# A change to a kernel

A Trainium2 kernel in Tile for eight cores. Each change is traced through the code before it is run; then its result is given, and at the end why.

## The inputs

From the reference program:

~~~python
kernel_name = 'mk_xattn_ffn_d1_seqx_r4_4917d7'
~~~

The reference program's inputs, by name, type and shape, before any split over the cores:

~~~text
x: bfloat16 [16, 256, 256]
ctx_768: bfloat16 [16, 256, 192]
L0_xattn_w_q: bfloat16 [256, 1024]
L0_xattn_w_k: bfloat16 [192, 1024]
L0_xattn_w_v: bfloat16 [192, 1024]
L0_xattn_w_o: bfloat16 [1024, 256]
L0_xattn_b_o: bfloat16 [256]
L0_ffn_router_w: bfloat16 [256, 8]
L0_ffn_router_b: bfloat16 [8]
L0_ffn_w1: bfloat16 [8, 256, 1024]
L0_ffn_b1: bfloat16 [8, 1024]
L0_ffn_w2: bfloat16 [8, 1024, 256]
L0_ffn_b2: bfloat16 [8, 256]
~~~

## The kernel

This version passes the check below.

~~~python
import concourse.bass as bass
from concourse import mybir
from concourse.alu_op_type import AluOpType as A
from concourse.bass import IndirectOffsetOnAxis
from concourse.libnrt import PhysicalAddress
from concourse.replica_groups import get_dma_mask_from_physical, logical_to_physical_core_id
AF = mybir.ActivationFunctionType
AX = mybir.AxisListType
BF = mybir.dt.bfloat16
F32 = mybir.dt.float32
F16 = mybir.dt.float16
U32 = mybir.dt.uint32
CORES = ("core_a", "core_b", "hbm")
NT = 4
NSL = 5
EPS = 1e-5
BIG = 65536.0
LIMIT = 1e15
EXT = 272
CR = 1.5 * 2.0 ** 30
def input_shard_spec():
    return {
        "x": (CORES, None, None),
        "ctx_768": (CORES, None, None),
        "L0_ffn_w1": (CORES, None, None),
        "L0_ffn_b1": (CORES, None),
        "L0_ffn_w2": (CORES, None, None),
        "L0_ffn_b2": (CORES, None),
    }
def kernel(tc, ins, outs):
    nc = tc.nc
    out = outs[0]
    V, S, P, T = nc.vector, nc.scalar, nc.gpsimd, nc.tensor
    with (
        tc.sbuf_pool(name="const", bufs=1) as cp,
        tc.sbuf_pool(name="work", bufs=2) as wp,
        tc.sbuf_pool(name="prob", bufs=4) as pp,
        tc.sbuf_pool(name="safe", bufs=1) as sp,
        tc.psum_pool(name="ps_s", bufs=2) as ps_s,
        tc.psum_pool(name="ps_o", bufs=1) as ps_o,
        tc.psum_pool(name="ps_m", bufs=2) as ps_m,
        tc.tile_pool(name="dram", bufs=1, space=bass.MemoryType.DRAM) as dp,
    ):
        def load(eng, name, shape, src, dt=BF):
            t = cp.tile(shape, dt, name=name)
            eng.dma_start(out=t[:], in_=src)
            return t
        x_src = ins["x"].rearrange("b (t p) d -> p b t d", p=128)
        c_src = ins["ctx_768"].rearrange("b (t p) d -> p b t d", p=128)
        wk_src, wv_src = ins["L0_xattn_w_k"], ins["L0_xattn_w_v"]
        wq_src = ins["L0_xattn_w_q"].rearrange("(k p) n -> p k n", p=128)
        xt = [cp.tile([128, 2, 256], BF, name=f"xt{b}") for b in range(2)]
        ctx = [cp.tile([128, 2, 256], BF, name=f"ctx{b}") for b in range(2)]
        wk = cp.tile([128, 2, 1024], BF, name="wk")
        wv = cp.tile([128, 2, 1024], BF, name="wv")
        wq = cp.tile([128, 2, 1024], BF, name="wq")
        sl = [slice(h * 512, (h + 1) * 512) for h in range(2)]
        def load_wk(eng, h):
            eng.dma_start(out=wk[:, 0, sl[h]], in_=wk_src[0:128, sl[h]])
            eng.dma_start(out=wk[0:64, 1, sl[h]], in_=wk_src[128:192, sl[h]])
        def load_wv(eng, h):
            eng.dma_start(out=wv[64:128, 1, sl[h]], in_=wv_src[128:192, sl[h]])
        nc.sync.dma_start(out=xt[0][:], in_=x_src[:, 0])
        nc.scalar.dma_start(out=ctx[0][:, :, 0:192], in_=c_src[:, 0])
        load_wk(nc.sync, 0)
        nc.scalar.dma_start(out=wv[:, 0, sl[0]], in_=wv_src[0:128, sl[0]])
        nc.sync.dma_start(out=wq[:, :, sl[0]], in_=wq_src[:, :, sl[0]])
        load_wv(nc.sync, 0)
        nc.sync.dma_start(out=xt[1][:], in_=x_src[:, 1])
        nc.sync.dma_start(out=wv[:, 0, sl[1]], in_=wv_src[0:128, sl[1]])
        load_wv(nc.sync, 1)
        nc.sync.dma_start(out=ctx[1][:, :, 0:192], in_=c_src[:, 1])
        nc.sync.dma_start(out=ctx[1][:, :, 192:256], in_=c_src[:, 1, :, 128:192])
        load_wk(nc.sync, 1)
        nc.sync.dma_start(out=wq[:, :, sl[1]], in_=wq_src[:, :, sl[1]])
        S.preload_act_table_set("natural_log_exp_and_others")
        epst = cp.tile([128, 1], F32, name="epst")
        V.memset(epst[:], EPS)
        onesb = cp.tile([128, 128], BF, name="onesb")
        V.memset(onesb[:], 1.0)
        ident = cp.tile([128, 128], BF, name="ident")
        mhalf = cp.tile([128, 1], F32, name="mhalf")
        rw = cp.tile([128, 2, 9], BF, name="rw")
        ET = mybir.EngineType
        with tc.manual_schedule(engines={ET.Pool}):
            P.affine_select(out=ident[:], in_=onesb[:], pattern=[[-1, 128]], compare_op=A.is_equal,
                            fill=0.0, base=0, channel_multiplier=1)
            P.memset(mhalf[:], -0.5)
            P.memset(rw[:, :, 8:9], 1.0)
            P.tensor_copy(ctx[0][:, :, 192:256], ctx[0][:, :, 128:192])
        bo = load(nc.sync, "bo", [128, 256], ins["L0_xattn_b_o"][None, :].broadcast_to([128, 256]))
        nc.sync.dma_start(out=rw[:, :, 0:8], in_=ins["L0_ffn_router_w"].rearrange("(k p) n -> p k n", p=128))
        boc = load(nc.sync, "boc", [128, 2], ins["L0_xattn_b_o"].rearrange("(k p) -> p k", p=128))
        rb = load(nc.sync, "rb", [128, 8], ins["L0_ffn_router_b"][None, :].broadcast_to([128, 8]))
        wo = cp.tile([128, 8, EXT], BF, name="wo")
        nc.sync.dma_start(out=wo[:, :, 0:256], in_=ins["L0_xattn_w_o"].rearrange("(k p) n -> p k n", p=128))
        wmine = load(nc.sync, "wmine", [128, 256], ins["L0_xattn_w_o"][bass.ds(nc.sync.partition_id() * 128, 128), :])
        b1 = load(nc.sync, "b1", [128, 8], ins["L0_ffn_b1"].rearrange("o (m p) -> p (o m)", p=128))
        b2 = load(nc.sync, "b2", [128, 256], ins["L0_ffn_b2"].broadcast_to([128, 256]))
        w1 = load(nc.sync, "w1", [128, 2, 1024], ins["L0_ffn_w1"].rearrange("o (k p) n -> p (o k) n", p=128))
        w2 = load(nc.sync, "w2", [128, 8, 256], ins["L0_ffn_w2"].rearrange("o (k p) n -> p (o k) n", p=128))
        def konst(name, shape, dt, pattern, base, cm):
            t = cp.tile(shape, dt, name=name)
            P.iota(t[:], pattern=pattern, base=base, channel_multiplier=cm, allow_small_or_imprecise_dtypes=True)
            return t
        mones = cp.tile([128, 128], BF, name="mones")
        P.memset(mones[:], -1.0)
        ntri = cp.tile([128, 128], BF, name="ntri")
        P.affine_select(out=ntri[:], in_=mones[:], pattern=[[-1, 128]], compare_op=A.is_gt,
                        fill=0.0, base=0, channel_multiplier=1)
        P.affine_select(out=ntri[:], in_=ntri[:], pattern=[[-1, 128]], compare_op=A.not_equal,
                        fill=-BIG, base=0, channel_multiplier=1)
        iota1 = konst("iota1", [128, 128, 8], F16, [[1, 128], [0, 8]], 1, 0)
        iotac = konst("iotac", [128, NSL, 32], F16, [[1, NSL], [0, 32]], 0, 0)
        kinds = cp.tile([128, 8, NT], F16, name="kinds")
        for j, base in ((0, -2048), (2, 1)):
            P.iota(kinds[:, :, j:j + 2], pattern=[[128, 8], [1024, 2]], base=base, channel_multiplier=1, allow_small_or_imprecise_dtypes=True)
        ones32 = cp.tile([128, 32], F32, name="ones32")
        P.memset(ones32[:], 1.0)
        xs = cp.tile([128, NSL, 256], BF, name="xs")
        Yb = dp.tile([4096, 256], BF, name="Yb")
        xb = cp.tile([128, NT, EXT], F32, name="xb")
        P.memset(xb[:, :, 264:EXT], 0.0)
        def residual(b):
            P.tensor_tensor(xb[:, 2 * b:2 * b + 2, 0:256], xt[b][:], bo[:, None, :].broadcast_to([128, 2, 256]), A.add)
        b1f = cp.tile([128, 8], F32, name="b1f")
        bocb = cp.tile([128, 2, 128], BF, name="bocb")
        def biases():
            P.tensor_copy(bocb[:], boc[:, :, None].broadcast_to([128, 2, 128]))
            P.tensor_copy(b1f[:], b1[:])
        def zero_Y():
            zero = cp.tile([128, 1024], F32, name="zero")
            P.memset(zero[:], 0.0)
            for i in range(4):
                nc.sync.dma_start(out=Yb[i * 1024:(i + 1) * 1024, :].rearrange("(p f) d -> p (f d)", p=128), in_=zero[:].bitcast(BF))
        zero_Y()
        tiles = {}
        def kept(nm, shape):
            if nm not in tiles:
                tiles[nm] = cp.tile(shape, F32, name=nm)
            return tiles[nm]
        def ln_stats(src, js, nm):
            n = len(js)
            st = kept("st" + nm, [128, n, 6])
            mv = kept("mv" + nm, [128, n, 2])
            for i, j in enumerate(js):
                V.bn_stats(st[:, i, :], src[:, j, 0:256])
            for i, j in enumerate(js):
                V.bn_aggr(mv[:, i, :], st[:, i, :])
            rs = kept("rs" + nm, [128, n])
            if nm in ("x0", "r1"):
                lv = kept("lv" + nm, [128, n])
                S.activation(lv[:], mv[:, :, 1], AF.Ln, bias=epst[:])
                S.activation(rs[:], lv[:], AF.Exp, scale=-0.5)
            else:
                P.tensor_tensor(rs[:], mv[:, :, 1], epst[:].broadcast_to([128, n]), A.add)
                P.tensor_tensor(rs[:], rs[:], mhalf[:].broadcast_to([128, n]), A.pow)
            return mv, rs
        cT = [cp.tile([128, 2, 256], BF, name=f"cT{b}") for b in range(2)]
        xT = [cp.tile([128, 2, 256], BF, name=f"xT{b}") for b in range(2)]
        def ctx_T(b):
            pc = ps_m.tile([128, 2, 256], BF, name="pc", tag="m")
            for k in range(2):
                for j in range(2):
                    T.transpose(pc[:, k, j * 128:(j + 1) * 128], ctx[b][:, j, k * 128:(k + 1) * 128], ident[:])
            (S.copy if b == 0 else V.tensor_copy)(cT[b][:], pc[:])
        def norm_x(b, st):
            mv, rs = st
            xh = cp.tile([128, 2, 256], BF, name=f"xh{b}")
            for j in range(2):
                V.tensor_scalar(xh[:, j, :], xt[b][:, j, :], mv[:, j, 0:1], rs[:, j:j + 1], A.subtract, A.mult)
            return xh
        def x_T(b, xh):
            pc = ps_m.tile([128, 2, 256], BF, name="pc", tag="m")
            for k in range(2):
                for j in range(2):
                    T.transpose(pc[:, k, j * 128:(j + 1) * 128], xh[:, j, k * 128:(k + 1) * 128], ident[:])
            V.tensor_copy(xT[b][:], pc[:])
        vv = cp.tile([128, NT, 1024], BF, name="vv")
        aT = cp.tile([128, 8, 512], BF, name="aT")
        ls = cp.tile([128, 2, 2, 256], F32, name="ls")
        def warm(n):
            ps = ps_s.tile([128, 2, 2, 256], F32, name="ps", tag="s")
            for _ in range(n):
                T.matmul(ps[:, 0, 0, 0:128], onesb[:], onesb[:], start=True, stop=True)
        def keep_warm(n):
            ps = ps_s.tile([128, 2, 2, 256], F32, name="ps", tag="s")
            for _ in range(n):
                T.matmul(ps[:, 0, 0, :], onesb[:], w1[:, 0, 0:256], start=True, stop=True)
        up, dn = slice(64, 128), slice(0, 64)
        def k_rest(pk, b, c):
            T.matmul(pk, wk[dn, 1, c], cT[b][dn, 1, :], start=True, stop=False)
        def k_main(pk, b, c):
            T.matmul(pk, wk[:, 0, c], cT[b][:, 0, :], start=False, stop=True)
        def q_all(pk, b, c):
            for k in range(2):
                T.matmul(pk, wq[:, k, c], xT[b][:, k, :], start=(k == 0), stop=(k == 1))
        def proj0(nm):
            pk = ps_s.tile([128, 2, 2, 256], F32, name="p0" + nm, tag="s")
            ts, cs = [], [slice(hp * 128, (hp + 1) * 128) for hp in range(2)]
            for hp in range(2):
                if nm == "q0":
                    q_all(pk[:, hp, 0, :], 0, cs[hp])
                else:
                    k_rest(pk[:, hp, 0, :], 0, cs[hp])
            if nm == "k0":
                for hp in range(2):
                    k_main(pk[:, hp, 0, :], 0, cs[hp])
            for hp in range(2):
                t = cp.tile([128, 256], BF, name=f"{nm}{hp}")
                (V.tensor_copy if nm == "q0" and hp == 0 else S.copy)(t[:], pk[:, hp, 0, :])
                ts.append(t[:])
            return ts
        def proj_qk(b, hp, pool, pk):
            c = bass.ds(hp * 128, 128)
            k_rest(pk[:, 0, :], b, c)
            k_main(pk[:, 0, :], b, c)
            q_all(pk[:, 1, :], b, c)
            kq = pool.tile([128, 2, 256], BF, name="kq")
            V.tensor_copy(kq[:], pk[:])
            return kq[:, 0, :], kq[:, 1, :]
        def project(j, h, b, hp):
            pv = ps_o.tile([128, 512], F32, name="pv", tag="o0")
            pks = [ps_m.tile([128, 2, 256], F32, name="pk", tag="m") for _ in range(2)]
            cs = [bass.ds((hp + i) * 128, 128) for i in range(2)]
            t = slice((j % 2) * 128, (j % 2 + 1) * 128)
            T.matmul(pv[:], cT[j // 2][up, 1, t], wv[up, 1, sl[h]], start=True, stop=False)
            for i in range(2):
                k_rest(pks[i][:, 0, :], b, cs[i])
            T.matmul(pv[:], cT[j // 2][:, 0, t], wv[:, 0, sl[h]], start=False, stop=True)
            V.tensor_copy(vv[:, j, h * 512:(h + 1) * 512], pv[:])
            kqs = []
            for i in range(2):
                k_main(pks[i][:, 0, :], b, cs[i])
                q_all(pks[i][:, 1, :], b, cs[i])
                kq = pp.tile([128, 2, 256], BF, name="kq")
                V.tensor_copy(kq[:], pks[i][:])
                kqs.append((kq[:, 0, :], kq[:, 1, :]))
            return kqs
        acc = cp.tile([128, 25], F32, name="acc")
        def scores(i, kq, presum=True):
            ps = ps_s.tile([128, 2, 2, 256], F32, name="ps", tag="s")
            for kt in range(2):
                for h in range(2):
                    r = slice(h * 64, (h + 1) * 64)
                    T.matmul(ps[:, h, kt, :], kq[0][r, kt * 128:(kt + 1) * 128], kq[1][r, :], start=True, stop=True)
            pT = pp.tile([128, 2, 2, 256], BF, name="pT")
            S.activation(pT[:].rearrange("p a b c -> p (a b c)"), ps[:].rearrange("p a b c -> p (a b c)"), AF.Exp, scale=0.125,
                         accum_out=acc[:, i:i + 1])
            if not presum:
                return pT, None
            pS = pp.tile([128, 2, 256], BF, name="pS")
            P.tensor_tensor(pS[:], pT[:, :, 0, :], pT[:, :, 1, :], A.add)
            return pT, pS
        def sums(s, pTs):
            su = ps_o.tile([128, 2, 256], F32, name="su", tag="o0") if s < 7 else ps_s.tile([128, 2, 256], F32, name="su7", tag="s")
            for i in range(2):
                if pTs[i][1] is None:
                    for kt in range(2):
                        for h in range(2):
                            T.matmul(su[h * 64:(h + 1) * 64, i, :], onesb[:, 0:64], pTs[i][0][:, h, kt, :],
                                     start=(kt == 0), stop=(kt == 1))
                else:
                    for h in range(2):
                        T.matmul(su[h * 64:(h + 1) * 64, i, :], onesb[:, 0:64], pTs[i][1][:, h, :], start=True, stop=True)
            return su
        def inverse(s, su):
            rc = wp.tile([128, 2, 256], F32, name="rc")
            parts = [slice(0, 2)] if s < 7 else [slice(0, 1), slice(1, 2)]
            for p in parts:
                S.activation(ls[:, s % 2, p, :], su[:, p], AF.Ln)
            for i, p in enumerate(parts):
                S.activation(rc[:, p], ls[:, s % 2, p, :], AF.Exp, scale=-1.0, accum_out=acc[:, 16 + s + i:17 + s + i])
            return rc, parts
        def values(s, pTs, inv):
            b, hp0 = divmod(2 * s, 8)
            rc, parts = inv
            av = ps_o.tile([128, 2, 256], F32, name="av", tag="o1") if s < 7 else ps_s.tile([128, 2, 256], F32, name="av7", tag="s")
            for i in range(2):
                for kt in range(2):
                    for h in range(2):
                        c = (2 * (hp0 + i) + h) * 64
                        T.matmul(av[h * 64:(h + 1) * 64, i, :], vv[:, 2 * b + kt, c:c + 64], pTs[i][0][:, h, kt, :],
                                 start=(kt == 0), stop=(kt == 1))
            def mult(i=0):
                p = parts[i]
                V.tensor_tensor(aT[:, hp0 + p.start:hp0 + p.stop, b * 256:(b + 1) * 256], av[:, p], rc[:, p], A.mult)
            return mult
        def count_safe():
            ok = cp.tile([128, 25], BF, name="ok")
            okb = cp.tile([128, 1], BF, name="okb")
            V.tensor_scalar(ok[:], acc[:], LIMIT, 0.0, A.is_lt, A.add, accum_out=okb[:])
            pk = ps_o.tile([128, 1], F32, name="pok", tag="o1")
            T.matmul(pk[0:1, :], onesb[:, 0:1], okb[:], start=True, stop=True)
            return pk
        cnt = cp.tile([1, 1], mybir.dt.int32, name="cnt")
        def is_unsafe():
            v = nc.values_load(cnt[0:1, 0:1], min_val=0, max_val=128 * 25)
            return v != 128 * 25
        def safe_attention(b):
            with tc.For_i(0, 8, 1) as hp:
                kq = proj_qk(b, hp, sp, ps_o.tile([128, 2, 256], F32, name="pks", tag="o0"))
                for h in range(2):
                    r = slice(h * 64, (h + 1) * 64)
                    ps = ps_o.tile([128, 2, 256], F32, name="pss", tag="o1")
                    for qt in range(2):
                        T.matmul(ps[:, qt, :], kq[1][r, qt * 128:(qt + 1) * 128], kq[0][r, :], start=True, stop=True)
                    nm = sp.tile([128, 2], F32, name="nm")
                    V.reduce_max(nm[:], ps[:], axis=AX.X)
                    V.tensor_scalar(nm[:], nm[:], -0.125, None, A.mult)
                    p = sp.tile([128, 2, 256], BF, name="psafe")
                    sm = sp.tile([128, 2], F32, name="smsafe")
                    for qt in range(2):
                        S.activation(p[:, qt, :], ps[:, qt, :], AF.Exp, scale=0.125, bias=nm[:, qt:qt + 1], accum_out=sm[:, qt:qt + 1])
                    V.reciprocal(sm[:], sm[:])
                    for qt in range(2):
                        V.tensor_scalar(p[:, qt, :], p[:, qt, :], sm[:, qt:qt + 1], None, A.mult)
                    pt = ps_o.tile([128, 2, 256], BF, name="ptsafe", tag="o0")
                    for kt in range(2):
                        for qt in range(2):
                            T.transpose(pt[:, kt, qt * 128:(qt + 1) * 128], p[:, qt, kt * 128:(kt + 1) * 128], ident[:])
                    pts = sp.tile([128, 2, 256], BF, name="ptss")
                    V.tensor_copy(pts[:], pt[:])
                    av = ps_o.tile([128, 256], F32, name="avsafe", tag="o1")
                    for kt in range(2):
                        T.matmul(av[:], vv[:, 2 * b + kt, bass.ds(hp * 128, 128)], pts[:, kt, :], start=(kt == 0), stop=(kt == 1))
                    V.tensor_copy(aT[r, bass.ds(hp, 1), b * 256:(b + 1) * 256], av[r, None, :])
        x2 = cp.tile([128, NT, EXT], F32, name="x2")
        hx = cp.tile([128, NT, 256], BF, name="hx")
        csn = cp.tile([128, 8], F32, name="csn")
        def xraw_T(b):
            pc = ps_m.tile([128, 2, 256], BF, name="pc", tag="m")
            for k in range(2):
                for j in range(2):
                    T.transpose(pc[:, k, j * 128:(j + 1) * 128], xt[b][:, j, k * 128:(k + 1) * 128], ident[:])
            xr = cp.tile([128, 2, 256], BF, name=f"xr{b}")
            S.copy(xr[:], pc[:])
            return xr
        G = cp.tile([128, 7, 9], F32, name="G")
        w8 = cp.tile([128, 6, 8], F32, name="w8")
        wrm = cp.tile([128, 16], BF, name="wrm")
        Wr = cp.tile([128, 8, 16], BF, name="Wr")
        woT = cp.tile([128, 2, 128], BF, name="woT")
        def wo_T():
            pc = ps_m.tile([128, 2, 128], BF, name="pc", tag="m")
            for k in range(2):
                T.transpose(pc[:, k, :], wmine[:, k * 128:(k + 1) * 128], ident[:])
            V.tensor_copy(woT[:], pc[:])
        def centred(i, n):
            P.tensor_tensor(w8[:, i:i + n, :], G[:, i:i + n, 8:9].broadcast_to([128, n, 8]), csn[:, None, :].broadcast_to([128, n, 8]), A.mult)
            P.tensor_tensor(w8[:, i:i + n, :], w8[:, i:i + n, :], G[:, i:i + n, 0:8], A.add)
        def router_rows():
            pb = ps_m.tile([128, 2, 9], F32, name="pb", tag="m")
            for k in range(2):
                T.matmul(pb[:, 0, :], woT[:, k, :], rw[:, k, :], start=(k == 0), stop=(k == 1))
            for k in range(2):
                T.matmul(pb[:, 1, :], onesb[:], rw[:, k, :], start=(k == 0), stop=(k == 1))
            V.tensor_copy(G[:, 5:7], pb[:])
            P.tensor_scalar(csn[:], G[:, 6, 0:8], -1.0 / 256, None, A.mult)
            centred(5, 1)
            P.tensor_copy(wrm[:, 0:8], w8[:, 5, :])
            P.tensor_tensor(wrm[:, 8:16], w8[:, 5, :], wrm[:, 0:8], A.subtract)
        def router_tokens(xrs):
            pb = ps_m.tile([128, 5, 9], F32, name="pb", tag="m")
            for j in range(NT):
                for k in range(2):
                    T.matmul(pb[:, j, :], xrs[j // 2][:, k, (j % 2) * 128:(j % 2 + 1) * 128], rw[:, k, :], start=(k == 0), stop=(k == 1))
            for k in range(2):
                T.matmul(pb[:, 4, :], bocb[:, k, :], rw[:, k, :], start=(k == 0), stop=(k == 1))
            V.tensor_copy(G[:, 0:5], pb[:])
            centred(0, 5)
            P.tensor_tensor(xb[:, :, 256:264], w8[:, 0:4, :], w8[:, 4:5, :].broadcast_to([128, 4, 8]), A.add)
        def w_o(j, hps=range(8), pw=None, pool=ps_m, tag="m", close=False):
            if pw is None:
                pw = pool.tile([128, EXT], F32, name="pw", tag=tag)
            for hp in hps:
                T.matmul(pw[:], aT[:, hp, j * 128:(j + 1) * 128], wo[:, hp, :], start=(hp == 0), stop=(hp == 7 or close))
            return pw
        def x2_add(j, pw):
            V.tensor_tensor(x2[:, j, :], pw[:], xb[:, j, :], A.add)
        sel = cp.tile([128, 8, NT], BF, name="sel")
        st4, mv4 = cp.tile([128, NT, 6], F32, name="st4"), cp.tile([128, NT, 2], F32, name="mv4")
        rs4, lv4 = cp.tile([128, NT], F32, name="rs4"), cp.tile([128, NT], F32, name="lv4")
        def stats(*js):
            for j in js:
                V.bn_stats(st4[:, j, :], x2[:, j, 0:256])
            for j in js:
                V.bn_aggr(mv4[:, j, :], st4[:, j, :])
        def rstd(*js):
            t = slice(js[0], js[-1] + 1)
            if js == (0,):
                P.tensor_tensor(rs4[:, t], mv4[:, t, 1], epst[:], A.add)
                P.tensor_tensor(rs4[:, t], rs4[:, t], mhalf[:], A.pow)
            else:
                S.activation(lv4[:, t], mv4[:, t, 1], AF.Ln, bias=epst[:])
                S.activation(rs4[:, t], lv4[:, t], AF.Exp, scale=-0.5)
        lg, mx = cp.tile([128, NT, 8], F32, name="lg"), cp.tile([128, NT, 8], F32, name="mx")
        ex = cp.tile([128, NT, 8], F32, name="ex")
        sm, rc4 = cp.tile([128, NT], F32, name="sm4"), cp.tile([128, NT], F32, name="rc4")
        def logits(*js):
            t = slice(js[0], js[-1] + 1)
            V.tensor_tensor(lg[:, t, :], x2[:, t, 256:264], x2[:, t, 264:272], A.add)
            for j in js:
                V.scalar_tensor_tensor(lg[:, j, :], lg[:, j, :], rs4[:, j:j + 1], rb[:], A.mult, A.add)
            for j in js:
                V.max(mx[:, j, :], lg[:, j, :])
        def select():
            V.tensor_tensor(sel[:].rearrange("p e j -> p j e"), lg[:], mx[:, :, 1:2].broadcast_to([128, NT, 8]), A.is_ge)
        dl, gs = cp.tile([128, NT, 8], F32, name="dl"), cp.tile([128, 8, NT], F16, name="gs")
        def gates():
            for j in range(NT):
                S.activation(ex[:, j, :], dl[:, j, :], AF.Exp, accum_out=sm[:, j:j + 1])
            S.activation(sm[:], sm[:], AF.Ln)
            S.activation(rc4[:], sm[:], AF.Exp, scale=-1.0)
            for j in range(NT):
                last = S.activation(gs[:, :, j], ex[:, j, :], AF.Copy, scale=rc4[:, j:j + 1])
            return last
        def normalized(eng, *js):
            for j in js:
                eng.tensor_scalar(hx[:, j, :], x2[:, j, 0:256], mv4[:, j, 0:1], rs4[:, j:j + 1], A.subtract, A.mult)
        X = dp.tile([4096, 256], BF, name="X")
        M = cp.tile([128, 8, NT], BF, name="M")
        Gr = cp.tile([128, 8, NT], F16, name="Gr")
        Yr = [cp.tile([128, 8, 256], BF, name=f"Yr{q}") for q in range(NT)]
        fin = [cp.tile([128, 256], BF, name=f"fin{q}") for q in range(NT)]
        every = [cp.tile([128, 8, 256], BF, name=f"every{q}") for q in range(NT)]
        shared = [t[:] for t in (M, Gr, Wr, X, *Yr, *every)]
        with tc.collective(replica_groups=[list(range(8))], shared_outs=shared, sems=15) as cc:
            def dispatch(qs, sem):
                return sum(cc.remote_dma_broadcast_einops(X[q * 1024:(q + 1) * 1024, :], hx[:, q, :], remote_sem=cc.sems[sem],
                                                          repeat="R p f -> S (R p) f") for q in qs)
            vjobs = [(1, 0), (0, 1), (1, 1), (2, 0), (3, 0), (2, 1), (3, 1)]
            with tc.manual_schedule(engines={ET.PE, ET.Activation, ET.DVE, ET.Pool}):
                warm(20)
                xh = norm_x(0, ln_stats(xt[0], range(2), "x0"))
                ctx_T(0)
                warm(6)
                x_T(0, xh)
                k0 = proj0("k0")
                kqs = list(zip(k0, proj0("q0")))
                pv = ps_o.tile([128, 512], F32, name="pv", tag="o0")
                T.matmul(pv[:], cT[0][:, 0, 0:128], wv[:, 0, sl[0]], start=True, stop=False)
                T.matmul(pv[:], cT[0][up, 1, 0:128], wv[up, 1, sl[0]], start=False, stop=True)
                V.tensor_copy(vv[:, 0, 0:512], pv[:])
                pTs, xrs, pws, mult = {}, [], None, {}
                for s in range(8):
                    pTs[s] = [scores(2 * s + i, kq, s < 7) for i, kq in enumerate(kqs)]
                    if s > 1:
                        mult[s - 2]()
                    if s < 7:
                        kqs = project(*vjobs[s], *divmod(2 * s + 2, 8))
                    if s == 7:
                        x2_add(0, w_o(0))
                        stats(0)
                        rstd(0)
                        normalized(P, 0)
                    if s > 0:
                        inv = inverse(s - 1, sums(s - 1, pTs[s - 1]))
                        mult[s - 1] = values(s - 1, pTs[s - 1], inv)
                    if s == 1:
                        ctx_T(1)
                        xh = norm_x(1, st)
                        wo_T()
                    if s == 2:
                        x_T(1, xh)
                        biases()
                        router_rows()
                        cc.remote_dma_broadcast_einops(Wr[:], wrm[:], remote_sem=cc.sems[13], repeat="R p f -> S p R f")
                        cc.wait_inc(cc.sems[13], 16, acquire=[Wr[:]])
                    if s in (3, 4):
                        residual(s - 3)
                        xrs.append(xraw_T(s - 3))
                    if s == 5:
                        P.tensor_copy(wo[:, :, 256:272], Wr[:])
                        router_tokens(xrs)
                    if s == 0:
                        st = ln_stats(xt[1], range(2), "x1")
                inv = inverse(7, sums(7, pTs[7]))
                mult[7] = values(7, pTs[7], inv)
                logits(0)
                mult[6]()
                pw1 = w_o(1, pool=ps_o, tag="o0")
                pws = [w_o(2, range(6))]
                mult[7](0)
                safe = count_safe()
                mult[7](1)
                V.tensor_copy(cnt[:], safe[0:1, :])
                pws.append(w_o(3, range(6)))
                for j in (2, 3):
                    w_o(j, range(6, 8), pws[j - 2])
                x2_add(1, pw1)
                stats(1)
                unsafe = is_unsafe()
                with tc.If(unsafe):
                    for b in range(2):
                        safe_attention(b)
                    for j in range(2):
                        x2_add(j, w_o(j, pool=ps_o, tag="o0"))
                        stats(j)
                    rstd(0)
                    normalized(V, 0)
                    logits(0)
                    for j in (2, 3):
                        w_o(j, range(8), pws[j - 2])
                cc.wait_inc(cc.sems[1], dispatch([0], 1), acquire=[X[:]])
                keep_warm(29)
                for j in (2, 3):
                    x2_add(j, pws[j - 2])
                stats(2, 3)
                rstd(1, 2, 3)
                logits(1, 2, 3)
                select()
                n = cc.remote_dma_broadcast_einops(M[:], sel[:], remote_sem=cc.sems[0], rearrange="R p S j -> S p R j")
                cc.wait_inc(cc.sems[0], n, acquire=[M[:]])
                normalized(P, 1)
                normalized(V, 2, 3)
                n = dispatch([2, 3], 2)
                V.tensor_tensor(dl[:], lg[:], mx[:, :, 0:1].broadcast_to([128, NT, 8]), A.subtract)
                last = gates()
                ng = cc.remote_dma_broadcast_einops(Gr[:], gs[:], remote_sem=cc.sems[14], rearrange="R p S j -> S p R j")
                n += dispatch([1], 2)
                cc.wait_inc(cc.sems[14], ng, acquire=[Gr[:]])
                cc.wait_inc(cc.sems[2], n, acquire=[X[:]])
            with tc.issue_after(last.ins):
                S.preload_act_table(AF.Gelu)
            xsT = cp.tile([128, 2, 640], BF, name="xsT")
            gate = cp.tile([128, NSL], F32, name="gate")
            hT = cp.tile([128, 8, 640], BF, name="hT")
            ys = cp.tile([128, NSL, 256], BF, name="ys")
            gb = cp.tile([128, NSL, 256], F32, name="gb")
            def slots_T(a):
                pc = ps_o.tile([128, 2, 128], BF, name="pcs", tag="o1")
                for k in range(2):
                    T.transpose(pc[:, k, :], xs[:, a, k * 128:(k + 1) * 128], ident[:])
                V.tensor_copy(xsT[:, :, a * 128:(a + 1) * 128], pc[:])
                P.tensor_scalar(gb[:, a, :], b2[:], gate[:, a:a + 1], None, A.mult)
            def hidden(m, lo, hi):
                ph = (ps_m if m % 2 else ps_s).tile([128, 512], F32, name="ph", tag="m" if m % 2 else "s")[:, 0:hi - lo]
                for k in range(2):
                    T.matmul(ph, w1[:, k, m * 128:(m + 1) * 128], xsT[:, k, lo:hi], start=(k == 0), stop=(k == 1))
                S.activation(hT[:, m, lo:hi], ph, AF.Gelu, bias=b1f[:, m:m + 1])
            def out_tile(a):
                py = ps_o.tile([128, 256], F32, name="py", tag=f"o{a % 2}")
                return py
            def out_step(py, a, m):
                T.matmul(py[:], hT[:, m, a * 128:(a + 1) * 128], w2[:, m, :], start=(m == 0), stop=(m == 7))
            def out_store(py, a):
                V.scalar_tensor_tensor(ys[:, a, :], py[:], gate[:, a:a + 1], gb[:, a, :], A.mult, A.add)
                st = P.indirect_dma_start(out=Yb[:, :], out_offset=IndirectOffsetOnAxis(ap=idy[:, a:a + 1], axis=0),
                                          in_=ys[:, a, :], in_offset=None, bounds_check=4095, oob_is_err=False)
                if a > 0:
                    tc.declare_no_dep(st.ins, group="scatter", reason="the scatters write different rows")
                tc.add_to_no_dep_group("scatter", st.ins)
            with tc.manual_schedule(engines={ET.PE, ET.Activation, ET.DVE}):
                pp1 = ps_o.tile([128, 2, 32], F32, name="pp1", tag="o0")
                T.matmul(pp1[:, 1, :], onesb[:], M[:], start=True, stop=True)
                T.matmul(pp1[:, 0, :], ntri[:], M[:], start=True, stop=True)
                keep_warm(18)
                sc = cp.tile([128, 32], F32, name="sc")
                V.tensor_tensor_scan(sc[:], ones32[:], pp1[:, 1], 0.0, A.mult, A.add)
                w = cp.tile([128, 32], F32, name="w")
                V.tensor_tensor(w[:], sc[:], pp1[:, 0], A.add)
                t = cp.tile([128, 32], F32, name="t")
                V.tensor_scalar(t[:], w[:], BIG - 64.5, CR, A.add, A.add)
                t2 = cp.tile([128, 32], F32, name="t2")
                V.tensor_scalar(t2[:], t[:], CR, BIG, A.subtract, A.subtract)
                ta = cp.tile([128, 32], F16, name="ta")
                V.tensor_scalar(ta[:], t[:], CR, 1 / 128, A.subtract, A.mult)
                bb = cp.tile([128, 32], F16, name="bb")
                V.tensor_tensor(bb[:], w[:], t2[:], A.subtract)
                oha = cp.tile([128, NSL, 32], F16, name="oha")
                V.tensor_tensor(oha[:], iotac[:], ta[:, None, :].broadcast_to([128, NSL, 32]), A.is_equal)
                rhs, rhg = (cp.tile([128, NSL, 32], F16, name=nm) for nm in ("rhs", "rhg"))
                ohbs = []
                pi = ps_o.tile([128, NSL], F32, name="pi", tag="o1")
                for lo, n in ((0, 8), (8, 8), (16, 8), (24, 4), (28, 4)):
                    ohb = cp.tile([128, 128, n], F16, name=f"ohb{lo}")
                    V.tensor_tensor(ohb[:], iota1[:, :, 0:n], bb[:, None, lo:lo + n].broadcast_to([128, 128, n]), A.is_equal)
                    ohbs.append((lo, n, ohb))
                    if lo == 0:
                        V.tensor_tensor(rhs[:], oha[:], kinds[:].rearrange("p r j -> p (r j)")[:, None, :].broadcast_to([128, NSL, 32]), A.mult)
                    for g in range(n):
                        T.matmul(pi[:], ohb[:, :, g], rhs[:, :, lo + g], start=(lo + g == 0), stop=(lo + g == 31))
                V.tensor_tensor(rhg[:], oha[:], Gr[:].rearrange("p r j -> p (r j)")[:, None, :].broadcast_to([128, NSL, 32]), A.mult)
                keep_warm(13)
                pg = ps_o.tile([128, NSL], F32, name="pg", tag="o0")
                for lo, n, ohb in ohbs:
                    for g in range(n):
                        T.matmul(pg[:], ohb[:, :, g], rhg[:, :, lo + g], start=(lo + g == 0), stop=(lo + g == 31))
                keep_warm(2)
                gt = cp.tile([128, NSL], F32, name="gt")
                V.tensor_scalar(gt[:], pi[:], 0.0, None, A.is_gt)
                idx = cp.tile([128, NSL], U32, name="idx")
                V.scalar_tensor_tensor(idx[:], pi[:], 2048.0, gt[:], A.add, A.subtract)
                none = cp.tile([128, NSL], F32, name="none")
                V.tensor_scalar(none[:], pi[:], 0.0, 8192.0, A.is_equal, A.mult)
                idy = cp.tile([128, NSL], U32, name="idy")
                V.tensor_tensor(idy[:], idx[:], none[:], A.add)
                for a in range(NSL):
                    P.indirect_dma_start(out=xs[:, a, :], out_offset=None, in_=X[:, :],
                                         in_offset=IndirectOffsetOnAxis(ap=idx[:, a:a + 1], axis=0),
                                         bounds_check=4095, oob_is_err=False)
                V.tensor_copy(gate[:], pg[:])
                slots_T(0)
                keep_warm(3)
                for m in range(8):
                    hidden(m, 0, 128)
                    if m in (3, 6):
                        slots_T(m // 3)
                py = out_tile(0)
                for m in range(8):
                    hidden(m, 128, 384)
                    out_step(py, 0, m)
                    if m in (2, 5):
                        slots_T(3 + m // 3)
                out_store(py, 0)
                for m in range(8):
                    hidden(m, 384, 640)
                    if m % 4 == 0:
                        py = out_tile(1 + m // 4)
                    for i in range(2):
                        out_step(py, 1 + m // 4, m % 4 * 2 + i)
                    if m % 4 == 3:
                        out_store(py, 1 + m // 4)
                for a in range(3, NSL):
                    py = out_tile(a)
                    for m in range(8):
                        out_step(py, a, m)
                    out_store(py, a)
                keep_warm(36)
            o = out[:, :, :].rearrange("(r b) (j p) f -> b j p r f", b=2, p=128)
            def return_rows(q):
                return cc.remote_dma_broadcast_einops(Yr[q][:], Yb[q * 1024:(q + 1) * 1024, :], remote_sem=cc.sems[3 + q], local_sem=cc.sems[12],
                                                      rearrange="R (S p) f -> S p R f", sizes={"p": 128})
            def combine(q, n):
                cc.wait_inc(cc.sems[3 + q], n, acquire=[Yr[q][:]])
                pf = ps_m.tile([128, 256], F32, name="pf", tag="m")
                for r in range(8):
                    T.matmul(pf[:], ident[:], Yr[q][:, r, :], start=(r == 0), stop=(r == 7))
                V.tensor_tensor(fin[q][:], pf[:], x2[:, q, 0:256], A.add)
            def gather(qs, last):
                for arm in tc.SwitchCoreId([ET.Pool, ET.SP, ET.Activation], n=128):
                    me = arm.logical % 8
                    first = arm.logical - me
                    to = PhysicalAddress.from_phys(logical_to_physical_core_id(first))
                    mask = [get_dma_mask_from_physical(logical_to_physical_core_id(first + r), to.phys) for r in range(8)]
                    for q in qs:
                        if me:
                            cc.remote_dma(every[q][:, me, :], fin[q][:], remote_sem=cc.sems[7 + q], pid=to.pnc, routing_id=to.rid,
                                          dma_engine_mask=mask[me], local_sem=cc.sems[11])
                        else:
                            cc.wait_inc(cc.sems[7 + q], sum(m.bit_count() for m in mask[1:]), acquire=[every[q][:]])
                    if me and last:
                        cc.wait_inc(cc.sems[11], NT * mask[me].bit_count(), acquire_for_writing=[f[:] for f in fin],
                                    block_collective=True)
                    if not me:
                        for q in qs:
                            eng = nc.sync if q % 2 == 0 else nc.scalar
                            eng.dma_start(out=o[q // 2, q % 2, :, 0, :], in_=fin[q][:])
                            eng.dma_start(out=o[q // 2, q % 2, :, 1:8, :], in_=every[q][:, 1:8, :])
            ns = [return_rows(q) for q in range(NT - 1)]
            combine(0, ns[0])
            gather([0], False)
            ns.append(return_rows(NT - 1))
            for q in range(1, NT):
                combine(q, ns[q])
            gather(range(1, NT), True)
            cc.wait_inc(cc.sems[12], NT * nc.gpsimd.remote_dma_broadcast_local_sem_inc, acquire_for_writing=[Yb[:, :]], block_collective=True)
~~~

## The check

Each version is built for the chip and then run in the instruction-level simulator with its race detector on. The run must end, and the outputs must be finite and agree with the reference within bounds. A version can fail by a data race, a semaphore race, a deadlock, NaN or inf, wrong values, a read of memory that it has not written, or a refusal by the build. The simulator fills memory that was never written with NaN and refuses most reads of bytes that still belong to an earlier tile. Tile gives a tile its slot at its first write; tiles of one tag take their slots in the order in which the code first writes them, while other ready work may be reordered; a deadlock over slots is found when the kernel is built.

## Change 1, to the kernel above

~~~diff
--- before.py
+++ after.py
@@ -55,20 +55,21 @@
         wv = cp.tile([128, 2, 1024], BF, name="wv")
         wq = cp.tile([128, 2, 1024], BF, name="wq")
         sl = [slice(h * 512, (h + 1) * 512) for h in range(2)]
+        def load_rest(eng, w, src):
+            for i in range(2):
+                eng.dma_start(out=w[i * 64:(i + 1) * 64, 1, :], in_=src[128:192, :])
         def load_wk(eng, h):
             eng.dma_start(out=wk[:, 0, sl[h]], in_=wk_src[0:128, sl[h]])
-            eng.dma_start(out=wk[0:64, 1, sl[h]], in_=wk_src[128:192, sl[h]])
-        def load_wv(eng, h):
-            eng.dma_start(out=wv[64:128, 1, sl[h]], in_=wv_src[128:192, sl[h]])
+            if h == 0:
+                load_rest(eng, wk, wk_src)
         nc.sync.dma_start(out=xt[0][:], in_=x_src[:, 0])
         nc.scalar.dma_start(out=ctx[0][:, :, 0:192], in_=c_src[:, 0])
         load_wk(nc.sync, 0)
         nc.scalar.dma_start(out=wv[:, 0, sl[0]], in_=wv_src[0:128, sl[0]])
         nc.sync.dma_start(out=wq[:, :, sl[0]], in_=wq_src[:, :, sl[0]])
-        load_wv(nc.sync, 0)
+        load_rest(nc.sync, wv, wv_src)
         nc.sync.dma_start(out=xt[1][:], in_=x_src[:, 1])
         nc.sync.dma_start(out=wv[:, 0, sl[1]], in_=wv_src[0:128, sl[1]])
-        load_wv(nc.sync, 1)
         nc.sync.dma_start(out=ctx[1][:, :, 0:192], in_=c_src[:, 1])
         nc.sync.dma_start(out=ctx[1][:, :, 192:256], in_=c_src[:, 1, :, 128:192])
         load_wk(nc.sync, 1)
@@ -187,9 +188,9 @@
             ps = ps_s.tile([128, 2, 2, 256], F32, name="ps", tag="s")
             for _ in range(n):
                 T.matmul(ps[:, 0, 0, :], onesb[:], w1[:, 0, 0:256], start=True, stop=True)
-        up, dn = slice(64, 128), slice(0, 64)
-        def k_rest(pk, b, c):
-            T.matmul(pk, wk[dn, 1, c], cT[b][dn, 1, :], start=True, stop=False)
+        rows = [slice(0, 64), slice(64, 128)]
+        def k_rest(pk, b, c, i=0):
+            T.matmul(pk, wk[rows[i], 1, c], cT[b][rows[i], 1, :], start=True, stop=False)
         def k_main(pk, b, c):
             T.matmul(pk, wk[:, 0, c], cT[b][:, 0, :], start=False, stop=True)
         def q_all(pk, b, c):
@@ -202,7 +203,7 @@
                 if nm == "q0":
                     q_all(pk[:, hp, 0, :], 0, cs[hp])
                 else:
-                    k_rest(pk[:, hp, 0, :], 0, cs[hp])
+                    k_rest(pk[:, hp, 0, :], 0, cs[hp], hp)
             if nm == "k0":
                 for hp in range(2):
                     k_main(pk[:, hp, 0, :], 0, cs[hp])
@@ -219,16 +220,11 @@
             kq = pool.tile([128, 2, 256], BF, name="kq")
             V.tensor_copy(kq[:], pk[:])
             return kq[:, 0, :], kq[:, 1, :]
-        def project(j, h, b, hp):
-            pv = ps_o.tile([128, 512], F32, name="pv", tag="o0")
+        def project(b, hp):
             pks = [ps_m.tile([128, 2, 256], F32, name="pk", tag="m") for _ in range(2)]
             cs = [bass.ds((hp + i) * 128, 128) for i in range(2)]
-            t = slice((j % 2) * 128, (j % 2 + 1) * 128)
-            T.matmul(pv[:], cT[j // 2][up, 1, t], wv[up, 1, sl[h]], start=True, stop=False)
             for i in range(2):
-                k_rest(pks[i][:, 0, :], b, cs[i])
-            T.matmul(pv[:], cT[j // 2][:, 0, t], wv[:, 0, sl[h]], start=False, stop=True)
-            V.tensor_copy(vv[:, j, h * 512:(h + 1) * 512], pv[:])
+                k_rest(pks[i][:, 0, :], b, cs[i], i)
             kqs = []
             for i in range(2):
                 k_main(pks[i][:, 0, :], b, cs[i])
@@ -237,6 +233,14 @@
                 V.tensor_copy(kq[:], pks[i][:])
                 kqs.append((kq[:, 0, :], kq[:, 1, :]))
             return kqs
+        def proj_v(j, h):
+            pv = ps_m.tile([128, 512], F32, name="pv", tag="m")
+            t = slice((j % 2) * 128, (j % 2 + 1) * 128)
+            T.matmul(pv[:], cT[j // 2][:, 0, t], wv[:, 0, sl[h]], start=True, stop=False)
+            for i in range(2):
+                c = slice(i * 256, (i + 1) * 256)
+                T.matmul(pv[:, c], cT[j // 2][rows[i], 1, t], wv[rows[i], 1, h * 512 + i * 256:h * 512 + (i + 1) * 256], start=False, stop=True)
+            V.tensor_copy(vv[:, j, h * 512:(h + 1) * 512], pv[:])
         acc = cp.tile([128, 25], F32, name="acc")
         def scores(i, kq, presum=True):
             ps = ps_s.tile([128, 2, 2, 256], F32, name="ps", tag="s")
@@ -334,7 +338,7 @@
                 for j in range(2):
                     T.transpose(pc[:, k, j * 128:(j + 1) * 128], xt[b][:, j, k * 128:(k + 1) * 128], ident[:])
             xr = cp.tile([128, 2, 256], BF, name=f"xr{b}")
-            S.copy(xr[:], pc[:])
+            V.tensor_copy(xr[:], pc[:])
             return xr
         G = cp.tile([128, 7, 9], F32, name="G")
         w8 = cp.tile([128, 6, 8], F32, name="w8")
@@ -438,17 +442,14 @@
                 x_T(0, xh)
                 k0 = proj0("k0")
                 kqs = list(zip(k0, proj0("q0")))
-                pv = ps_o.tile([128, 512], F32, name="pv", tag="o0")
-                T.matmul(pv[:], cT[0][:, 0, 0:128], wv[:, 0, sl[0]], start=True, stop=False)
-                T.matmul(pv[:], cT[0][up, 1, 0:128], wv[up, 1, sl[0]], start=False, stop=True)
-                V.tensor_copy(vv[:, 0, 0:512], pv[:])
+                proj_v(0, 0)
                 pTs, xrs, pws, mult = {}, [], None, {}
                 for s in range(8):
                     pTs[s] = [scores(2 * s + i, kq, s < 7) for i, kq in enumerate(kqs)]
                     if s > 1:
                         mult[s - 2]()
                     if s < 7:
-                        kqs = project(*vjobs[s], *divmod(2 * s + 2, 8))
+                        kqs = project(*divmod(2 * s + 2, 8))
                     if s == 7:
                         x2_add(0, w_o(0))
                         stats(0)
@@ -473,6 +474,8 @@
                     if s == 5:
                         P.tensor_copy(wo[:, :, 256:272], Wr[:])
                         router_tokens(xrs)
+                    if s < 7:
+                        proj_v(*vjobs[s])
                     if s == 0:
                         st = ln_stats(xt[1], range(2), "x1")
                 inv = inverse(7, sums(7, pTs[7]))
~~~

### Trace

1. Hunks in order.
 - Loads: `load_rest` fills `w[0:64, 1, :]` and `w[64:128, 1, :]`, both from source rows 128:192, for `wk` and `wv`. `load_wv` is gone, and `load_wk` calls `load_rest` only for h == 0.
 - `k_rest` gains `i`, which picks partitions 0:64 or 64:128. `up` and `dn` go, `rows` comes.
 - `proj0` passes `hp` as `i`.
 - `project` loses its `pv` part (tag "o0") and passes `i`.
 - New `proj_v`: one `pv` [128, 512] F32 tile, `ps_m` tag "m", three matmuls, one V copy into `vv`.
 - `xraw_T`: `S.copy` becomes `V.tensor_copy`.
 - The opening `pv` block becomes `proj_v(0, 0)`. The loop calls `project(*divmod(2 * s + 2, 8))` early and `proj_v(*vjobs[s])` late.

2. Loads: is every byte of `wk[:, 1, :]` and `wv[:, 1, :]` written before it is read? `load_rest` runs i = 0, 1 over all 1024 columns, so both 64-row halves hold source rows 128:192. `load_wk(nc.sync, 1)` still writes `wk[:, 0, 512:1024]`; the four `wv[:, 0, ...]` and `wk[:, 0, ...]` halves all remain. Shapes match: [64, 1024] against [64, 1024].

3. Does the duplicated half of `cT` exist for both row choices? `ctx[b][:, :, 192:256]` is a copy of columns 128:192 (`P.tensor_copy` for b = 0, a DMA for b = 1). After `ctx_T`, `cT[b][0:64, 1, :]` and `cT[b][64:128, 1, :]` therefore hold the same features 128..191. Either half with the matching weight half gives the same product, so the values are right.

4. Remaining uses of `up` and `dn`: `k_rest`, `project` and the opening `pv` used them, and all three are rewritten. `proj_qk` calls `k_rest(pk[:, 0, :], b, c)` with i = 0, the old rows. No stale name is left.

5. `proj0` with rows 0:64 for hp = 0 and 64:128 for hp = 1. Do those two row tiles meet in one bank? `pk` is [128, 2, 2, 256] F32, 4096 bytes per partition, two banks; `pk[:, hp, 0, :]` starts at byte hp * 2048. hp = 0 lies in the first bank and hp = 1 in the second. Separate banks.

6. `project`: i = 0 writes `pks[0][:, 0, :]` from rows 0:64, and i = 1 writes `pks[1][:, 0, :]` from rows 64:128. Each `pks` tile is [128, 2, 256] F32, 2048 bytes, its own bank. `k_main` then contracts all 128 rows. `q_all` on the same tile starts a new group in columns 256:512 after the k group is complete, so clearing bits there harms nothing.

7. `proj_v`, by hand for (j, h) = (0, 0). `pv` is 512 * 4 = 2048 bytes: exactly one bank. The first matmul has `start=True` over 512 columns from all 128 rows; its bits are set in every column. Then i = 0: `T.matmul(pv[:, 0:256], cT[0][0:64, 1, 0:128], wv[0:64, 1, 0:256], start=False, ...)`. Then i = 1: `T.matmul(pv[:, 256:512], cT[0][64:128, 1, 0:128], wv[64:128, 1, 256:512], start=False, ...)`. Columns and weights agree and each half accumulates once, so arithmetically the result is correct.

8. Are the last two matmuls ordered against each other? They have K = 64; one sits in array rows 0..63, the other in 64..127: different row tiles. The Trainium skill's TensorE page says matmuls in distinct row groups run concurrently, starts about 4 ns apart; each streams 256 columns, so they overlap for nearly their whole length. Both output [128, 256] into the same bank, on all four quadrants. The PSUM page states that different row tiles cannot access one bank at the same time, that software must synchronise them, and that such writes into one bank × quadrant raise `PSUM_COLLISION`; disjoint columns do not help, since the guard is by bank × quadrant.

9. Does something close this? Both instructions are on the PE queue and belong to the same tile, so Tile gives them queue order only, which does not cover different row tiles. No instruction of another engine stands between them: the loop issues i = 0 and i = 1 back to back. Nor does a 128-row matmul separate them; the full one comes before both. Hence the two writes are unordered on one bank.

10. Does an older site already do this? In `scores`, h selects the row half and `ps[:, h, kt, :]` puts each h in its own 2 KiB bank. In the old `project`, the `up` matmul wrote `pv` and the `dn` ones wrote `pks`. In `safe_attention`, each `pss` tile is written from one `r` only. In `sums` and `values` the halves are column tiles with K = 128. So only `proj_v` puts two row tiles in one bank, eight times: once before the loop and for s = 0..6.

11. Moved `vv` writes: are they in time? `values(0)` at s = 1 reads j = 0, 1 columns 0:256; (0, 0) precedes the loop and (1, 0) ends s = 0. `values(2)` at s = 3 reads columns 512 up of j = 0, 1; they come at s = 1 and s = 2. `values(4)` at s = 5 reads j = 2, 3; (2, 0) and (3, 0) come at s = 3, 4. `values(6)` at s = 7 has (2, 1), (3, 1) from s = 5, 6. In time throughout.

12. Slots of tag "m", two of them. At s = 3: two `pk`, freed by the two `kq` copies on V; then `pc` of `xraw_T`, freed by the moved V copy; then `pv`, freed by its V copy. Each release is on V before the V work that depends on the next tile, and PE issues in that same order. At s = 5, `pb` and then `pv` follow likewise. No cycle appears. Tag "o0" merely loses its `pv` users.

13. `V.tensor_copy(xr[:], pc[:])` takes one PSUM input, BF, and writes SBUF: legal.

14. Weighing: loads, values, slots and `vv` timing all hold. The fault is the pair of row-tile matmuls into the single bank of `pv`, met first at `proj_v(0, 0)` on every schedule, because both sit next to each other in the PE order. The forecast is a race report of a PSUM bank conflict; the remaining doubt is only whether the detector treats disjoint columns as harmless.

Verdict before the run: it fails with a data race (chance of passing: 7 in 100).

### Result

The version failed with a data race.

~~~text
concourse.bass_interp.WorkerRaceCondition: Worker process crashed during simulation: 1 (exit code 1), 2 (exit code 1), 3 (exit code 1), 4 (exit code 1), 5 (exit code 1), 6 (exit code 1), 7 (exit code 1), 8 (exit code 1)
Worker 1 raised bass_rust.PsumBankConflict: PSUM bank conflict (core 0): PE WRITE(pv_323) and the earlier PE WRITE(pv_323) both use PSUM bank 6, partitions 0-31, and nothing orders them: the earlier instruction is PE instruction #88 and engine PE is only synchronized with PE instructions through #68. PSUM collision: two Tensor Engine matmuls from different row tiles (stationary operands at SBUF partitions 0 and 64, tiling mode 64x128) write the same PSUM bank quadrant (partitions 0-127 and 0-127) without ordering. The PE array runs different row tiles of one tiling mode concurrently; on trn2 t [cut]
Prior Instruction I-325 :  PE Matmult wait:S[DMAHW7_88]>=16 out=[dt.float32@pv_323_set:[[512, 128], [1, 256]]] in=[dt.bfloat16@wv_122_set+1024:[[2048, 64], [1, 256]], dt.bfloat16@cT0_203_set+256:[[512, 64], [1, 128]]] start_tensor_calc=False stop_tensor_calc=True tile_size=(64, 128) tile_position=(0, 0) ldweights=False  update:S[PE_88]++1 layer=timed_kernel
Current Instruction I-326 :  PE Matmult wait:S[DMAHW0_88]>=32 out=[dt.float32@pv_323_set+256:[[512, 128], [1, 256]]] in=[dt.bfloat16@wv_122_set+132352:[[2048, 64], [1, 256]], dt.bfloat16@cT0_203_set+33024:[[512, 64], [1, 128]]] start_tensor_calc=False stop_tensor_calc=True tile_size=(64, 128) tile_position=(64, 0) ldweights=False  update:S[PE_88]++1 layer=timed_kernel
Prior Instruction Traceback:
File "kernel.py", line 445, in kernel
proj_v(0, 0)
File "kernel.py", line 242, in proj_v
T.matmul(pv[:, c], cT[j // 2][rows[i], 1, t], wv[rows[i], 1, h * 512 + i * 256:h * 512 + (i + 1) * 256], start=False, stop=True)
Current Instruction Traceback:
File
~~~

## Trying a fix

Steps 8 and 9 found it: instruction #88 (I-325, partition 0) and I-326 (partition 64) are `proj_v`'s i = 0 and 1, both writing `pv_323` in bank 6, PE synchronized only through #68. One bank per row tile keeps the split; step 10 clears other sites.

~~~diff
--- before.py
+++ after.py
@@ -235,11 +235,13 @@
             return kqs
         def proj_v(j, h):
-            pv = ps_m.tile([128, 512], F32, name="pv", tag="m")
+            pvs = [ps_m.tile([128, 256], F32, name="pv", tag="m") for _ in range(2)]
             t = slice((j % 2) * 128, (j % 2 + 1) * 128)
-            T.matmul(pv[:], cT[j // 2][:, 0, t], wv[:, 0, sl[h]], start=True, stop=False)
-            for i in range(2):
-                c = slice(i * 256, (i + 1) * 256)
-                T.matmul(pv[:, c], cT[j // 2][rows[i], 1, t], wv[rows[i], 1, h * 512 + i * 256:h * 512 + (i + 1) * 256], start=False, stop=True)
-            V.tensor_copy(vv[:, j, h * 512:(h + 1) * 512], pv[:])
+            cs = [slice(h * 512 + i * 256, h * 512 + (i + 1) * 256) for i in range(2)]
+            for i in range(2):
+                T.matmul(pvs[i][:], cT[j // 2][:, 0, t], wv[:, 0, cs[i]], start=True, stop=False)
+            for i in range(2):
+                T.matmul(pvs[i][:], cT[j // 2][rows[i], 1, t], wv[rows[i], 1, cs[i]], start=False, stop=True)
+            for i in range(2):
+                V.tensor_copy(vv[:, j, cs[i]], pvs[i][:])
         acc = cp.tile([128, 25], F32, name="acc")
         def scores(i, kq, presum=True):
~~~

The two live `pv` tiles take the two one-bank slots of tag "m", so each row tile writes its own bank after its own `start=True` matmul. PSUM stays at 4 + 2 + 2 = 8 banks. The new risk is slot pressure: both slots must be free at each call. Every earlier "m" tile of the loop is already freed by a V copy, and `w_o` takes the tag only from s = 7. A hidden later fault remains a small risk. Chance of passing: 91 in 100.

The patched version passed the check.

The pass bears out that the two row tiles no longer meet in one bank and that taking both "m" slots per call causes no deadlock; the patched version was not run on a chip. The patch cures the fault and keeps both row halves in use, each in a bank of its own. It gives up a free "m" slot during `proj_v` and adds one full-row matmul and one V copy per call. No other place needs mending.

## Why change 1 failed

The deciding rule is in the message and in the Trainium skill's PSUM page: different row tiles may not write one bank at the same time, and software must order them. Before the change the `up` matmul was the only half-height writer of `pv`, since the `dn` ones wrote `pks`.

The hazard is real on the chip. The PSUM page measured error 1004 on trn2 for two such TensorE writes at four or more fp32 columns per matmul; here there are 256.

The trace in hindsight. The forecast was right. Step 8 decided it, and step 9 closed the escape through queue order. The deciding steps 8, 9 and 10 hold.

The doubt left in step 14, "whether the detector treats disjoint columns as harmless", is settled: columns 0:256 and 256:512 of one bank are reported. The prediction of `proj_v(0, 0)` as the first site is also confirmed.

The failing run stopped there, so the `vv` timing of step 11 was not run to its end in it. A deadlock over slots is found when the kernel is built, and this version was built, so step 12's finding of no cycle had already held. The patched version keeps the places of the `proj_v` calls, takes two "m" slots in each instead of one, and passes.

To carry over. When a change puts matmuls on different row tiles, such as the row halves at SBUF partitions 0 and 64, check that those of one tiling mode from different row tiles which nothing orders write different PSUM banks or different quadrants; disjoint columns of one bank quadrant and issue order on the PE queue are not enough.
